# A change to a kernel

A Trainium2 kernel in raw Bass. Each change is traced through the code before it is run; then its result is given, and at the end why.

## The inputs

From the reference program:

~~~python
kernel_name = 'mk_audio_tower_d1_tok_audfeat512_r4_345cf1'
~~~

The reference program's inputs, by name, type and shape:

~~~text
x: float32 [8, 750, 80]
L0_tok_W: float32 [128, 400]
L0_tok_b: float32 [128]
L0_tok_gamma: float32 [128]
L0_tok_beta: float32 [128]
L0_ffn_fc1_w: float32 [512, 128]
L0_ffn_fc1_b: float32 [512]
L0_ffn_fc2_w: float32 [64, 512]
L0_ffn_fc2_b: float32 [64]
~~~

## The kernel

This version passes the check below. Parts that the changes do not touch are left out, as marked.

~~~python
import concourse.bass as bass
from concourse import mybir
from contextlib import ExitStack
FP32 = mybir.dt.float32
F32R = mybir.dt.float32r
FP16 = mybir.dt.float16
U16 = mybir.dt.uint16
ALU = mybir.AluOpType
ACT = mybir.ActivationFunctionType
AXIS = mybir.AxisListType
B, L, D = 8, 750, 80
TAPS = 5
C = 128
HID = 512
T = L - (TAPS - 1)
NP = T // 2
P = 128
EPS = 1e-5
NB = -(-NP // P)
NT = 2 * NB
ROWS = [min(P, NP - P * j) for j in range(NB)]
NPE = NP + 1
TPAD = NP + P * NB
PF = 2 * D
PB = PF - P
SPAN = 3
NPX = L // 2
XROWS = [min(P, NPX - P * j) for j in range(NB)]
XW = P + SPAN * PB
WPAD = D + P + SPAN * PF
X_DMAS = 5
X_BUFS = 3
ON_PE = 2
HB = 2 * PB
KC = HID // P
CH = C // 2
LN_STEPS = 6
WARM_START = 9
WARM_NORM, WARM_Z = 6, 14
CLEAR = 32
SHIFT = -64.0
def tower_kernel(nc, x, tok_w, tok_b, tok_gamma, tok_beta, fc1_w, fc1_b, fc2_w, fc2_b, consts, out):
    ctx = ExitStack()
    with ctx:
        def sb(name, shape, dt=FP32):
            return ctx.enter_context(nc.sbuf_tensor(name, shape, dt))
        def ps(name, shape, dt=FP32):
            return ctx.enter_context(nc.psum_tensor(name, shape, dt))
        def sem(name):
            return ctx.enter_context(nc.semaphore(name))
        warm = sb("warm", [P, 512], FP16)
        interp2 = sb("interp2", [P, P])[:, :]
        half2 = sb("half2", [P, P])[:, :]
        spread = sb("spread", [P, P])[:, :]
        ident = sb("ident", [P, P])[:, :]
        wpad = sb("wpad", [P, WPAD])
        wb = sb("wb", [P, 2, SPAN, PB])
        bias_c = sb("bias_c", [P, 1])
        gamma_c = sb("gamma_c", [P, 1])
        beta_c = sb("beta_c", [P, 1])
        fc1_rows = sb("fc1_rows", [P, KC, C])
        fc1_bias = sb("fc1_bias", [P, KC])
        fc2_rows = sb("fc2_rows", [CH, HID])
        fc2_bias = sb("fc2_bias", [P, 1])
        shift_c = sb("shift_c", [P, 1])
        w_hi = sb("w_hi", [P, 2, SPAN + 1, C], F32R)
        w_lo = sb("w_lo", [P, 2, SPAN + 1, C], F32R)
        w_both = sb("w_both", [P, C], F32R)
        fc1_t = sb("fc1_t", [C, HID])
        fc1_hi = sb("fc1_hi", [P, HID], F32R)
        fc1_lo = sb("fc1_lo", [P, HID], F32R)
        fc2_t = sb("fc2_t", [P, KC, CH])
        xin = [sb(f"xin{v}", [P, NB, XW]) for v in range(X_BUFS)]
        x_halves = sb("x_halves", [P, 2, NB * P], U16)
        xt_halves = sb("xt_halves", [P, 2, NB * P], U16)
        xt = [sb(f"xt{u}", [P, NB * P]) for u in range(2)]
        xa_hi = [sb(f"xa_hi{u}", [P, NPX + 1], F32R) for u in range(2)]
        xa_lo = [sb(f"xa_lo{u}", [P, NPX + 1], F32R) for u in range(2)]
        xb_hi = [sb(f"xb_hi{u}", [SPAN * PB, NPE], F32R) for u in range(2)]
        xb_lo = [sb(f"xb_lo{u}", [SPAN * PB, NPE], F32R) for u in range(2)]
        xb_both = [sb(f"xb_both{u}", [P, NPE], F32R) for u in range(2)]
        y = sb("y", [C, (B - 1) * T + TPAD])
        bn = sb("bn", [C, 2 * B + 1, 6])
        bn_part = sb("bn_part", [C, 2])
        bn_mv = sb("bn_mv", [C, 2])
        bn_var = sb("bn_var", [C, 1])
        bn_rstd = sb("bn_rstd", [C, 1])
        minus_half = sb("minus_half", [P, 2 * NT])
        table_c = sb("table_c", [C, 1])
        bn_mean_neg = sb("bn_mean_neg", [C, 1])
        bn_scale = sb("bn_scale", [C, 1])
        bn_shift = sb("bn_shift", [C, 1])
        h_ch = sb("h_ch", [C, TPAD])
        h_pl = sb("h_pl", [C, 2, NB * P])
        h_halves = sb("h_halves", [C, 2, NT * P], U16)
        ht_halves = sb("ht_halves", [P, 2, NT, C], U16)
        z = [sb(f"z{u}", [P, NT, C + 1]) for u in range(2)]
        z_split = sb("z_split", [P, 2, 2, NB, C], FP16)
        zt = sb("zt", [C, 2, 2, NB * P], FP16)
        e = sb("e", [P, NT, TPAD])
        rden = sb("rden", [P, NT])
        h2 = sb("h2", [P, NT, C])
        n = sb("n", [P, NT, C])
        ln = sb("ln", [P, 2 * NT, 6])
        ln_sum = sb("ln_sum", [P, 2 * NT, 2])
        ln_dif = sb("ln_dif", [P, 2 * NT])
# ... lines 107 to 112 left out
        q = sb("q", [P, NB, C])
        ll2 = sb("ll2", [P, NB, CH])
        ll_hl = sb("ll_hl", [P, NB, 2, CH], F32R)
        ll_t = sb("ll_t", [P, B, NPE], F32R)
        r = sb("r", [P, B, NB, 2, C])
        def h(b, i):
            return r[:, b, i % NB, i // NB, :]
        def h_all(b):
            return r[:, b, :, :, :].rearrange("p j t c -> p t j c")
        g = [sb(f"g{u}", [P, KC, NPE]) for u in range(2)]
        u_sb = [sb(f"u_sb{u}", [P, NB * P]) for u in range(2)]
        change = [sb(f"change{u}", [P, NB, CH]) for u in range(2)]
        fc1_raw = g[0][:, 1:3, :].rearrange("p k n -> p (k n)")[:, 0:HID]
        bank03 = ps("bank03", [P, 4, 512])
        bank45 = ps("bank45", [P, 2, 512])
        bank67 = ps("bank67", [P, 2, 512])
        wt_ps = bank03[:, 0:2, :].rearrange("p a (g c) -> p a g c", c=C)
        fc1t_ps, fold_ps = bank03[:, 2, :], bank45[:, 0, :]
        fc2t_ps = bank03[:, 0, 0:KC * CH]
        xa_ps, xb_ps = bank67[:, 0, 0:NPX], bank67[0:SPAN * PB, 1, 0:NP]
        y_ps = bank45
        s_flat = [bank03[:, 2 * v:2 * v + 2, :].rearrange("p a n -> p (a n)") for v in range(2)]
        mirror_ps = bank67.rearrange("p a n -> p (a n)")
        o_ps = bank45
        h_ps = bank67.rearrange("p a n -> p (a n)")[:, 0:NT * C].rearrange("p (t c) -> p t c", c=C)
        def h0_ps(i):
            bank = bank03[:, i - NB, :] if i >= NB else bank03[:, NB, :] if i == 0 else bank67[:, i - 1, :]
            return bank[:, 0:C]
        zt0_ps = bank03[:, 2:4, 0:NPE]
        ll_ps = bank67[:, 0, 0:NPE]
        f_ps = bank03
        u_ps = bank67
        d_ps = bank45
        d_last_ps = bank03[:, 0:NB, 0:C]
        warm_ps = bank45[:, 1, :]
        ll_last_ps = bank45[:, 1, 0:NPE]
        warm_ok = sem("warm_ok")
        ident_in, cst_in = sem("ident_in"), sem("cst_in")
        bias_in = sem("bias_in")
        w_in = sem("w_in")
        col_in = sem("col_in")
        fc_in = sem("fc_in")
        x_in = [sem(f"x_in{v}") for v in range(X_BUFS)]
        x_halves_ok, xt_in, xt_ok = sem("x_halves_ok"), sem("xt_in"), sem("xt_ok")
        x_clear = sem("x_clear")
        out_done = sem("out_done")
        cleared = sem("cleared")
        wb_ok = sem("wb_ok")
        wt_tr = sem("wt_tr")
        w_hi_ok, w_lo_ok = sem("w_hi_ok"), sem("w_lo_ok")
        w_both_ok = sem("w_both_ok")
        x_tr = sem("x_tr")
        x_hi_ok, x_lo_ok = sem("x_hi_ok"), sem("x_lo_ok")
        xa_tr, xa_hi_ok = sem("xa_tr"), sem("xa_hi_ok")
        y_mm = sem("y_mm")
        y_ok = sem("y_ok")
        y_st = sem("y_st")
        bn_step = sem("bn_step")
        bn_rstd_ok = sem("bn_rstd_ok")
        bn_ok = sem("bn_ok")
        fct_tr = sem("fct_tr")
        fct_ok = sem("fct_ok")
        fold_mm = sem("fold_mm")
        folded_ok = sem("folded_ok")
        fold_ok = sem("fold_ok")
        h_ch_ok = sem("h_ch_ok")
        h_tr = sem("h_tr")
        fc2_ok = sem("fc2_ok")
        h_ok = sem("h_ok")
        h1_ok = sem("h1_ok")
        o_clear = sem("o_clear")
        h_ch_odd_ok, h0_tr = sem("h_ch_odd_ok"), sem("h0_tr")
        st0_ok, ln0_step = sem("st0_ok"), sem("ln0_step")
        rstd0_ok, h_odd_ok = sem("rstd0_ok"), sem("h_odd_ok")
        z0_dve, z0_act = sem("z0_dve"), sem("z0_act")
# ... lines 188 to 216 left out
        change_ok, half_bias_ok, stored_last = sem("change_ok"), sem("half_bias_ok"), sem("stored_last")
        half_in, spread_ok, d_last = sem("half_in"), sem("spread_ok"), sem("d_last")
        block = ctx.enter_context(nc.Block())
        x_v = x.rearrange("b (p two) d -> b p (two d)", two=2)
        out_v = out.rearrange("b (p two) c -> b p (two c)", two=2)
        FULL = P * (NB - 1)
        def tile_cols(i):
            return (i // NB) * NP + (i % NB) * P
        S_END = 512 + NP
        def upper(i):
            return slice(S_END - T + tile_cols(i), S_END)
        def mirror_at(i):
            return 512 if i == NT - 2 else 0
        @block.sync
        def _(sp):
            def load_x(b, u):
                sp.dma_start(xin[u][:, 0:NB - 1, 0:PF], x_v[b, 0:FULL, :].rearrange("(j p) n -> p j n", p=P))\
                  .then_inc(x_in[u], 16)
                sp.dma_start(xin[u][0:XROWS[-1], NB - 1, 0:PF], x_v[b, FULL:NPX, :]).then_inc(x_in[u], 16)
                for s in range(1, SPAN):
                    sp.dma_start(xin[u][:, 0:NB - 1, P + s * PB:P + (s + 1) * PB],
                                 x_v[b, s:s + FULL, P:PF].rearrange("(j p) n -> p j n", p=P)).then_inc(x_in[u], 16)
                at = x_v[b, FULL + 1:FULL + 2, P:PF].offset
                sp.dma_start(xin[u][0:ROWS[-1], NB - 1, PF:XW].rearrange("p (s n) -> p s n", n=PB),
                             bass.AP(tensor=x.tensor, offset=at, ap=[[PF, ROWS[-1]], [PF, SPAN - 1], [1, PB]]))\
                  .then_inc(x_in[u], 16)
            def next_x(b):
                if b >= X_BUFS:
                    sp.wait_ge(x_tr, b - X_BUFS + 1)
                if b - X_BUFS >= ON_PE:
                    sp.wait_ge(x_halves_ok, 2 * (b - X_BUFS - ON_PE + 1))
                load_x(b, b % X_BUFS)
            def transpose_frames(b):
                m = b - ON_PE
                for half in range(2):
                    sp.wait_ge(x_halves_ok, 2 * m + half + 1)
                    if m > 0:
                        sp.wait_ge(xt_ok, m)
                    sp.dma_start_transpose(xt_halves[:, half, :].rearrange("c (j p) -> c j p", p=P),
                                           x_halves[:, half, :]).then_inc(xt_in, 16)
            next_x(0)
            next_x(1)
            sp.dma_start(bias_c[:, :], tok_b.rearrange("(p a) -> p a", a=1)).then_inc(bias_in, 16)
            next_x(2)
            next_x(3)
            transpose_frames(2)
            next_x(4)
            transpose_frames(3)
            sp.dma_start(interp2, consts[:, 0:P]).then_inc(cst_in, 16)
            sp.dma_start(half2, consts[:, P:2 * P]).then_inc(half_in, 16)
            next_x(5)
            transpose_frames(4)
            sp.dma_start(fc1_rows[:, :, :], fc1_w.rearrange("(k p) c -> p k c", p=P)).then_inc(fc_in, 16)
            next_x(6)
            transpose_frames(5)
            sp.dma_start(fc2_rows[:, :], fc2_w).then_inc(fc_in, 16)
            next_x(7)
            transpose_frames(6)
            for col, src in ((gamma_c, tok_gamma), (beta_c, tok_beta)):
                sp.dma_start(col[:, :], src.rearrange("(p a) -> p a", a=1)).then_inc(col_in, 16)
            transpose_frames(7)
            for k in range(KC):
                sp.dma_start(fc1_bias[:, k:k + 1], fc1_b[P * k:P * k + P].rearrange("(p a) -> p a", a=1))\
                  .then_inc(col_in, 16)
            sp.dma_start(fc2_bias[0:CH, :], fc2_b.rearrange("(p a) -> p a", a=1)).then_inc(col_in, 16)
            def transpose_z(b):
                sp.wait_ge(s_mm, NT * b)
                for par in range(2):
                    sp.wait_ge(z_split_ok, 2 * b - 1 + par)
                    sp.dma_start_transpose(zt[:, par, :, :].rearrange("c h (j p) -> c (h j) p", p=P),
                                           z_split[:, par, :, :, :].rearrange("p h j c -> p (h j c)"))\
                      .then_inc(zt_in, 16)
            def transpose_half(k, half):
                sp.wait_ge(h_halves_ok, 2 * k - 1 + half)
                if k > 1:
                    sp.wait_ge(h_merged, k - 1)
                sp.dma_start_transpose(ht_halves[:, half, :, :], h_halves[:, half, :]).then_inc(ht_in, 16)
            def transpose_halves(k):
                for half in range(2):
                    transpose_half(k, half)
            transpose_z(1)
            transpose_halves(1)
            for b in range(2, B):
                if b == 2:
                    transpose_half(b, 0)
                elif b <= B - 3:
                    transpose_halves(b)
                transpose_z(b)
                if b == 2:
                    transpose_half(b, 1)
            def store_blocks(b):
                sp.dma_start(out_v[b, 0:FULL, :].rearrange("(j p) n -> p j n", p=P),
                             r[:, b, 0:NB - 1, :, :].rearrange("p j t c -> p j (t c)")).then_inc(out_done, 16)
            def store_rest(b):
                sp.dma_start(out_v[b, FULL:NP, :],
                             r[0:ROWS[-1], b, NB - 1, :, :].rearrange("p t c -> p (t c)")).then_inc(out_done, 16)
            with sp.Fori(0, B - 1) as b:
                sp.wait_ge(o_ok, b + 1)
                store_blocks(b)
                store_rest(b)
            sp.wait_ge(out_done, 32 * (B - 1))
            sp.wait_ge(stored_last, 32)
        @block.gpsimd
        def _(pool):
            pool.memset(shift_c[:, :], SHIFT).then_inc(cleared, 1)
            pool.memset(minus_half[:, :], -0.5)
            pool.memset(wpad[:, 0:D], 0.0)
            pool.memset(wpad[:, D + TAPS * D:], 0.0).then_inc(cleared, 1)
            for u in range(2):
                pool.memset(xa_hi[u][:, NPX:NPX + 1].bitcast(FP32), 0.0)
                pool.memset(xa_lo[u][:, NPX:NPX + 1].bitcast(FP32), 0.0)
                pool.memset(xb_hi[u][:, NP:NPE].bitcast(FP32), 0.0)
                pool.memset(xb_lo[u][:, NP:NPE].bitcast(FP32), 0.0)
                pool.memset(xb_both[u][:, NP:NPE].bitcast(FP32), 0.0)
            pool.memset(y[:, B * T:], 0.0)
            pool.memset(zt[:, :, :, NPE:], 0.0)
            pool.memset(u_sb[0][:, NPE:], 0.0)
            pool.memset(u_sb[1][:, NPE:], 0.0).then_inc(r_ok, 1)
            for u in range(2):
                pool.memset(z[u][:, :, C:C + 1], 1.0).then_inc(cleared, 1)
            def split_frames(b):
                m, v = b - ON_PE, b % X_BUFS
                pool.wait_ge(x_in[v], 16 * X_DMAS * (b // X_BUFS + 1))
                for half in range(2):
                    if m > 0:
                        pool.wait_ge(xt_in, 32 * (m - 1) + 16 * (half + 1))
                    words = xin[v][:, 0:NB - 1, 0:P].bitcast(U16).rearrange("p j (n two) -> p j n two", two=2)
                    pool.tensor_copy(x_halves[:, half, 0:P * (NB - 1)].rearrange("p (j n) -> p j n", n=P),
                                     words[:, :, :, half])
                    rest = xin[v][0:XROWS[-1], NB - 1, 0:P].bitcast(U16).rearrange("p (n two) -> p n two", two=2)
                    pool.tensor_copy(x_halves[0:XROWS[-1], half, P * (NB - 1):], rest[:, :, half])\
                        .then_inc(x_halves_ok, 1)
            def join_frames(b):
                m, u = b - ON_PE, b % 2
                pool.wait_ge(xt_in, 32 * (m + 1))
                if m > 1:
                    pool.wait_ge(x_lo_ok, b - 1)
                words = xt[u][:, :].bitcast(U16).rearrange("p (n two) -> p n two", two=2)
                for half in range(2):
                    last = pool.tensor_copy(words[:, :, half], xt_halves[:, half, :])
                last.then_inc(xt_ok, 1)
            pool.wait_ge(x_clear, 1)
            split_frames(2)
            for b in range(3, B):
                join_frames(b - 1)
                split_frames(b)
            join_frames(B - 1)
            pool.wait_ge(half_in, 16)
            pool.tensor_tensor(spread, half2, half2, ALU.add).then_inc(spread_ok, 1)
            pool.wait_ge(bn_step, 2)
            pool.tensor_tensor(bn_rstd[:, :], bn_var[:, :], minus_half[:, 0:1], ALU.pow).then_inc(bn_rstd_ok, 1)
            for par in (1, 0):
                lo, hi = NT + NB * par, NT + NB * par + NB
                pool.wait_ge(ln0_step, 5 if par == 1 else 11)
                pool.tensor_tensor(ln_rstd[:, lo:hi], ln_var[:, lo:hi], minus_half[:, 0:NB], ALU.pow)\
                    .then_inc(rstd0_ok, 1)
            pool.wait_ge(folded_ok, 1)
            pool.wait_ge(zt_lo_ok, 1)
            pool.tensor_tensor(fc1_lo[:, :], fc1_raw, fc1_hi[:, :].bitcast(FP32), ALU.subtract)\
                .then_inc(fold_ok, 1)
            def split_h(k):
                pool.wait_ge(h_pl_ok, k)
                if k > 1:
                    pool.wait_ge(ht_in, 32 * (k - 1))
                pairs = h_pl[:, :, :].rearrange("c a n -> c (a n)").bitcast(U16).rearrange("c (n two) -> c n two", two=2)
                for half in range(2):
                    pool.tensor_copy(h_halves[:, half, :], pairs[:, :, half]).then_inc(h_halves_ok, 1)
            def merge_h(k):
                pool.wait_ge(ht_in, 32 * k)
                pairs = h_all(k + 2).bitcast(U16).rearrange("p t j (c two) -> p t j c two", two=2)
                for half in range(2):
                    last = pool.tensor_copy(pairs[:, :, :, :, half],
                                            ht_halves[:, half, :, :].rearrange("p (t j) c -> p t j c", t=2))
                last.then_inc(h_merged, 1)
            def first_power(m):
                pool.wait_ge(ln1_step, LN_STEPS * (m - 1) + 5)
                pool.tensor_tensor(ln_rstd[:, NT:], ln_var[:, NT:], minus_half[:, 0:NT], ALU.pow)\
                    .then_inc(rstd1_ok, 1)
            def second_power(b):
                pool.wait_ge(ln2_step, LN_STEPS * b + 5)
                pool.tensor_tensor(ln_rstd[:, 0:NT], ln_var[:, 0:NT], minus_half[:, 0:NT], ALU.pow)\
                    .then_inc(rstd2_ok, 1)
# ... lines 399 to 411 left out
        def _(pe):
            def keep_warm(products):
                for _ in range(products):
                    nc.tensor.matmul(warm_ps, warm[:, 0:P], warm[:, :], start=True, stop=True)
            def transpose_w(par):
                off = D * (1 - par)
                for s in range(SPAN):
                    nc.tensor.transpose(wt_ps[:, par, s, :], wpad[:, off + PF * s:off + PF * s + P], ident)
                if par == 0:
                    pe.wait_ge(wb_ok, 1)
                nc.tensor.transpose(wt_ps[0:SPAN * PB, par, SPAN, :],
                                    wb[:, par, :, :].rearrange("p s n -> p (s n)"), ident).then_inc(wt_tr, 1)
            def transpose_x(b):
                v = b % X_BUFS
                pe.wait_ge(x_in[v], 16 * X_DMAS * (b // X_BUFS + 1))
                if b > 0:
                    pe.wait_ge(x_lo_ok, b)
                if b < ON_PE:
                    for j in range(NB):
                        last = nc.tensor.transpose(xa_ps[:, P * j:P * j + XROWS[j]], xin[v][0:XROWS[j], j, 0:P],
                                                   ident[0:XROWS[j], 0:XROWS[j]])
                    last.then_inc(xa_tr, 1)
                for j in range(NB):
# ... lines 435 to 437 left out
            def context_products(b, u):
                for par in range(2):
# ... lines 440 to 442 left out
                    for w, (xa, xb), ready in ((w_hi, (xa_hi, xb_hi), x_hi_ok), (w_hi, (xa_lo, xb_lo), x_lo_ok),
                                               (w_lo, (xa_hi, xb_hi), None)):
                        first = isinstance(b, int) and b == 0 and par == 0 and k == 0
                        if par == 0 and ready is not None and not first:
                            pe.wait_ge(ready, b + 1)
                            if b >= ON_PE and ready is x_hi_ok:
                                pe.wait_ge(xa_hi_ok, b + 1)
                        if par == 0 and ready is None and isinstance(b, int) and b == 0:
# ... lines 451 to 490 left out
            pe.wait_ge(cst_in, 16)
            for k in range(KC):
                last = nc.tensor.transpose(fc1t_ps[:, P * k:P * k + P], fc1_rows[:, k, :], ident)
            last.then_inc(ll_tr, 1)
            for k in range(KC):
                last = nc.tensor.transpose(fc2t_ps[:, CH * k:CH * k + CH], fc2_rows[:, P * k:P * k + P],
                                           ident[0:CH, 0:CH])
            last.then_inc(fct_tr, 1)
            pe.wait_ge(fct_ok, 1)
            pe.wait_ge(y_ok, 2 * B - 1)
            nc.tensor.matmul(fold_ps, interp2, fc1_t[:, :], start=True, stop=True).then_inc(fold_mm, 1)
            def transpose_h(b):
                pe.wait_ge(h_ch_ok, b + NB)
                for i in range(NT):
                    at = tile_cols(i)
                    last = nc.tensor.transpose(h_ps[:, i, :], h_ch[:, at:at + P], ident)
                last.then_inc(h_tr, 1)
            def start_attention():
# ... lines 509 to 518 left out
                def transpose_z0(i):
                    par, j = i // NB, i % NB
                    rows = min(P, NPE - P * j)
                    return nc.tensor.transpose(zt0_ps[:, par, P * j:P * j + rows], z[0][0:rows, i, 0:C],
                                               ident[0:rows, 0:rows])
# ... lines 524 to 534 left out
                transpose_h(1)
            def transpose_ll(b, dst):
                pe.wait_ge(ll_lo_ok, b + 1)
                for j in range(NB):
                    rows = min(P, NPE - P * j)
                    last = nc.tensor.transpose(dst[:, P * j:P * j + rows],
                                               ll_hl[0:rows, j, :, :].rearrange("p a c -> p (a c)").bitcast(FP32),
                                               ident[0:rows, 0:rows])
                last.then_inc(ll_tr, 1)
            def upper_scores(b, i):
# ... lines 545 to 551 left out
                if ahead:
                    pe.wait_ge(zt0_odd_ok, 1)
                    for dst, par, cols in rows:
                        nc.tensor.matmul(dst, w_hi_z, zt[:, par, 0, cols], start=True, stop=False)
                    pe.wait_ge(zt_lo_ok, 1)
                for dst, par, cols in rows:
                    if not ahead:
                        nc.tensor.matmul(dst, w_hi_z, zt[:, par, 0, cols], start=True, stop=False)
                    nc.tensor.matmul(dst, w_hi_z, zt[:, par, 1, cols], start=False, stop=False)
                    last = nc.tensor.matmul(dst, w_lo_z, zt[:, par, 0, cols], start=False, stop=True)
                last.then_inc(s_mm, 1)
            def mirror(b, i):
# ... lines 564 to 600 left out
            def hidden(b):
                if b == B - 1:
                    pe.wait_ge(ll_last_ok, 1)
                else:
                    pe.wait_ge(ll_t_ok, b + 2)
                for k in range(KC):
                    if isinstance(b, int) and b == 0:
                        pe.wait_ge(e_ok, B * NT)
                    else:
                        pe.wait_ge(g_ok, KC * b - (KC - 1) + k)
                    rhs = ll_t[:, b, :]
                    nc.tensor.matmul(f_ps[:, k, 0:NPE], fc1_hi[:, P * k:P * k + P], rhs, start=True, stop=False)
                    nc.tensor.matmul(f_ps[:, k, 0:NPE], fc1_lo[:, P * k:P * k + P], rhs, start=False, stop=True)\
                      .then_inc(f_mm, 1)
            def project(b, u):
                if isinstance(b, int) and b < 2:
                    pe.wait_ge(ll_t_ok, B)
                else:
                    pe.wait_ge(u_ok, b - 1)
                for k in range(KC):
                    pe.wait_ge(g_ok, KC * b + k + 1)
                    rows = slice(CH * (k % 2), CH * (k % 2) + CH)
                    last = nc.tensor.matmul(u_ps[rows, u, 0:NPE], fc2_t[:, k, :], g[u][:, k, :],
                                            start=(k < 2), stop=(k >= KC - 2))
                last.then_inc(u_mm, 1)
            def attention(b, u, last=False):
# ... lines 627 to 669 left out
            def transpose_change(b, u):
                pe.wait_ge(u_ok, b + 1)
                if b == 0:
                    pe.wait_ge(h2_ok, 2 * B)
                elif b > 1:
                    pe.wait_ge(change_ok, b - 1)
                for j in range(NB):
                    last = nc.tensor.transpose(d_ps[:, u, C * j:C * j + C], u_sb[u][:, P * j:P * j + P], ident)
                last.then_inc(d_tr, 1)
            def spread_last():
                pe.wait_ge(spread_ok, 1)
                for j in range(NB):
                    pe.wait_ge(u_ok, B + j)
                    nc.tensor.matmul(d_last_ps[:, j, :], u_sb[1][:, P * j:P * j + P], spread, start=True, stop=True)\
                      .then_inc(d_last, 1)
# ... lines 685 to 702 left out
            pe.wait_ge(ll_last_ok, 1)
            transpose_change(5, 1)
            project(6, 0)
            hidden(7)
            transpose_change(6, 0)
            project(7, 1)
            spread_last()
        @block.scalar
        def _(act):
            act.dma_start(ident, consts[:, 2 * P:3 * P]).then_inc(ident_in, 16)
            act.dma_start(wpad[:, D:D + TAPS * D], tok_w).then_inc(w_in, 16)
            act.wait_ge(cleared, 1)
            nc.scalar.activation(table_c[:, :], shift_c[:, :], ACT.Exp)
            nc.scalar.activation(ln_off[:, 0:1], shift_c[:, :], ACT.Copy).then_inc(ll_t_ok, 1)
            def weights_hi(par):
                act.wait_ge(wt_tr, par + 1)
                nc.scalar.activation(w_hi[:, par, 0:SPAN, :], wt_ps[:, par, 0:SPAN, :], ACT.Copy)
                nc.scalar.activation(w_hi[0:SPAN * PB, par, SPAN, :], wt_ps[0:SPAN * PB, par, SPAN, :], ACT.Copy)\
                  .then_inc(w_hi_ok, 1)
            def frames_hi(b, u):
                if b < ON_PE:
                    act.wait_ge(xa_tr, b + 1)
                    nc.scalar.activation(xa_hi[u][:, 0:NPX], xa_ps, ACT.Copy).then_inc(xa_hi_ok, 1)
                else:
                    act.wait_ge(y_mm, 2 * b - 2)
                act.wait_ge(x_tr, b + 1)
                nc.scalar.activation(xb_both[u][0:HB, 0:NP], xb_ps[0:HB, :], ACT.Copy)
                nc.scalar.activation(xb_hi[u][:, 0:NP], xb_ps, ACT.Copy).then_inc(x_hi_ok, 1)
                if b >= ON_PE:
                    act.wait_ge(xt_ok, b - ON_PE + 1)
                    nc.scalar.activation(xa_hi[u][:, 0:NPX], xt[u][:, 0:NPX], ACT.Copy).then_inc(xa_hi_ok, 1)
            def relu(b):
                for par in range(2):
                    act.wait_ge(y_mm, 2 * b + par + 1)
                    nc.scalar.activation(y[:, bass.ds(b * T + par * NP, NP)], y_ps[:, par, 0:NP], ACT.Relu,
                                         bias=bias_c[:, :]).then_inc(y_ok, 1)
            weights_hi(0)
            frames_hi(0, 0)
            act.wait_ge(w_hi_ok, 1)
            for at in (0, HB):
                nc.scalar.activation(w_both[at:at + HB, :], w_hi[0:HB, 0, SPAN, :].bitcast(FP32), ACT.Copy)\
                  .then_inc(w_both_ok, 1)
            weights_hi(1)
            frames_hi(1, 1)
            act.wait_ge(bias_in, 16)
            relu(0)
            for b in range(1, B):
                if b + 1 < B:
                    frames_hi(b + 1, (b + 1) % 2)
                relu(b)
            act.wait_ge(col_in, 16 * (3 + KC))
            act.wait_ge(fct_tr, 1)
            nc.scalar.activation(fc1_t[:, :], fc1t_ps, ACT.Copy).then_inc(fct_ok, 1)
            nc.scalar.activation(fc2_t[:, :, :], fc2t_ps.rearrange("p (k c) -> p k c", c=CH), ACT.Copy, scale=0.5).then_inc(fc2_ok, 1)
            def normalise_channels(b):
                if isinstance(b, int) and b == 1:
                    act.wait_ge(h0_tr, NT)
                else:
                    act.wait_ge(h_tr, b - 1)
                nc.scalar.activation(h_ch[:, :], y[:, bass.ds(b * T, TPAD)], ACT.Identity,
                                     bias=bn_shift[:, :], scale=bn_scale[:, :]).then_inc(h_ch_ok, 1)
            def normalise_halves(k):
                if k > 1:
                    act.wait_ge(h_halves_ok, 2 * k - 2)
                for par in range(2):
                    at = (k + 2) * T + par * NP
                    last = nc.scalar.activation(h_pl[:, par, :], y[:, at:at + NB * P], ACT.Identity,
                                                bias=bn_shift[:, :], scale=bn_scale[:, :])
                last.then_inc(h_pl_ok, 1)
            def copy_h(b):
                act.wait_ge(h_tr, b)
                nc.scalar.activation(h_all(b), h_ps.rearrange("p (t j) c -> p t j c", t=2), ACT.Copy).then_inc(h_ok, 1)
            def exponentials(b, i):
                act.wait_ge(s_mm, NT * b + i + 1)
                if i == 0 and b > 0:
                    act.wait_ge(e0_free, b)
                if i == 1 and b > 0:
                    act.wait_ge(o_mm, 2 * b)
                nc.scalar.activation(e[:, i, tile_cols(i):T], s_flat[i % 2][:, upper(i)],
                                     ACT.Exp, bias=shift_c[:, :]).then_inc(e_ok, 1)
            def copy_mirror(b, i):
                act.wait_ge(mirror_tr, (NT - 1) * b + i + 1)
                rows, at = ROWS[i % NB], mirror_at(i)
                src = mirror_ps[:, at:at + P * (NT - 1 - i)].rearrange("p (k n) -> p k n", n=P)[:, :, 0:rows]
                nc.scalar.activation(e[:, i + 1:NT, tile_cols(i):tile_cols(i) + rows], src, ACT.Copy)\
                  .then_inc(mirror_ok, 1)
            def split_hi(b, u, par):
                act.wait_ge(z_ok, 2 * b - 1 + par)
                nc.scalar.activation(z_split[:, par, 0, :, :], z[u][:, NB * par:NB * par + NB, 0:C], ACT.Copy)\
                  .then_inc(z_hi_ok, 1)
            def second_norm(b, lo=0, hi=NT):
                if lo == 0:
                    act.wait_ge(off_ok, b + 1)
                    act.wait_ge(r_ok, b + 1)
                for i in range(lo, hi):
                    last = nc.scalar.activation(n[:, i, :], h2[:, i, :], ACT.Identity,
                                                bias=ln_off[:, i:i + 1], scale=ln_rstd[:, i:i + 1])
                if hi == NT:
                    last.then_inc(n_ok, 1)
            def copy_ll(b, src):
                act.wait_ge(ll_tr, b + 2)
                nc.scalar.activation(ll_t[:, b, :], src, ACT.Copy).then_inc(ll_t_ok, 1)
            def attention(b, u, last=False):
                exponentials(b, 0)
# ... lines 807 to 836 left out
            def gelu(b, u):
                if b >= 2:
                    act.wait_ge(u_mm, b - 1)
                for k in range(KC):
                    act.wait_ge(f_mm, KC * b + k + 1)
                    nc.scalar.activation(g[u][:, k, :], f_ps[:, k, 0:NPE], ACT.Gelu,
                                         bias=fc1_bias[:, k:k + 1]).then_inc(g_ok, 1)
            def start_attention():
                act.wait_ge(bn_ok, 2)
# ... lines 846 to 857 left out
                act.wait_ge(h_ok, 1)
                act.wait_ge(off0_ok, 1)
                nc.scalar.activation(z[0][:, 2, 0:C], h(0, 2), ACT.Identity,
                                     bias=ln_off[:, 2:3], scale=ln_rstd[:, NT + 2:NT + 3]).then_inc(z0_act, 1)
                act.wait_ge(z0_odd_tr, 1)
                nc.scalar.activation(zt[:, 1, 0, 0:NPE], zt0_ps[:, 1, :], ACT.Copy).then_inc(zt0_odd_ok, 1)
                act.wait_ge(z_tr, 1)
                nc.scalar.activation(zt[:, 0, 0, 0:NPE], zt0_ps[:, 0, :], ACT.Copy).then_inc(zt_hi_ok, 1)
                nc.scalar.activation(fc1_raw, fold_ps, ACT.Copy, scale=2.0).then_inc(folded_ok, 1)
            start_attention()
            attention(0, 0)
            for b in range(1, B - 1):
                attention(b, b % 2)
            attention(B - 1, 1, last=True)
            gelu(2, 0)
            gelu(3, 1)
            second_norm(B - 1)
            gelu(4, 0)
            gelu(5, 1)
            gelu(6, 0)
            gelu(7, 1)
            act.wait_ge(o_ok, B)
            act.dma_start(out_v[B - 1, 0:FULL, :].rearrange("(j p) n -> p j n", p=P),
                          r[:, B - 1, 0:NB - 1, :, :].rearrange("p j t c -> p j (t c)")).then_inc(stored_last, 16)
            act.wait_ge(o_ok, B + 1)
            act.dma_start(out_v[B - 1, FULL:NP, :],
                          r[0:ROWS[-1], B - 1, NB - 1, :, :].rearrange("p t c -> p (t c)")).then_inc(stored_last, 16)
        @block.vector
        def _(dve):
            nc.vector.memset(warm[:, :], 0.0).then_inc(warm_ok, 1)
            nc.vector.memset(fc2_bias[CH:, :], 0.0)
            nc.vector.memset(x_halves[CLEAR * (XROWS[-1] // CLEAR):, :, P * (NB - 1):], 0).then_inc(x_clear, 1)
            dve.wait_ge(w_in, 16)
            dve.wait_ge(cleared, 2)
            for par in range(2):
                at = D * (1 - par) + P
                last = nc.vector.tensor_copy(
                    wb[:, par, :, :], wpad[:, at:at + SPAN * PF].rearrange("p (s n) -> p s n", n=PF)[:, :, 0:PB])
            last.then_inc(wb_ok, 1)
            def frames_lo(b, u):
                if b < ON_PE:
                    dve.wait_ge(xa_hi_ok, b + 1)
                    nc.vector.tensor_tensor(xa_lo[u][:, 0:NPX], xa_ps, xa_hi[u][:, 0:NPX].bitcast(FP32),
                                            ALU.subtract)
                dve.wait_ge(x_hi_ok, b + 1)
                nc.vector.tensor_tensor(xb_both[u][HB:P, 0:NP], xb_ps[0:HB, :],
                                        xb_hi[u][0:HB, 0:NP].bitcast(FP32), ALU.subtract)
                last = nc.vector.tensor_tensor(xb_lo[u][:, 0:NP], xb_ps, xb_hi[u][:, 0:NP].bitcast(FP32), ALU.subtract)
                if b >= ON_PE:
                    dve.wait_ge(xa_hi_ok, b + 1)
                    last = nc.vector.tensor_tensor(xa_lo[u][:, 0:NPX], xt[u][:, 0:NPX],
                                                   xa_hi[u][:, 0:NPX].bitcast(FP32), ALU.subtract)
                last.then_inc(x_lo_ok, 1)
            def channel_stats(b):
                for par in range(2):
                    dve.wait_ge(y_ok, 2 * b + par + 1)
                    nc.vector.bn_stats(bn[:, bass.ds(2 * b + par, 1), :].rearrange("p a s -> p (a s)"),
                                       y[:, bass.ds(b * T + par * NP, NP)]).then_inc(y_st, 1)
            def weights_lo(par):
                dve.wait_ge(w_hi_ok, par + 1)
                nc.vector.tensor_tensor(w_lo[:, par, 0:SPAN, :], wt_ps[:, par, 0:SPAN, :],
                                        w_hi[:, par, 0:SPAN, :].bitcast(FP32), ALU.subtract)
                nc.vector.tensor_tensor(w_lo[0:SPAN * PB, par, SPAN, :], wt_ps[0:SPAN * PB, par, SPAN, :],
                                        w_hi[0:SPAN * PB, par, SPAN, :].bitcast(FP32), ALU.subtract)\
                  .then_inc(w_lo_ok, 1)
# ... lines 923 to 930 left out
            EARLY = (2 * B - 2) * NP / 2.0
# ... lines 932 to 941 left out
            dve.wait_ge(y_st, 2 * B)
            dve.wait_ge(col_in, 16 * (3 + KC))
            dve.wait_ge(bn_early, 4)
            nc.vector.bn_aggr(bn_mv[:, :], bn[:, 2 * B - 2:, :].rearrange("p a s -> p (a s)")).then_inc(bn_step, 1)
            dve.wait_ge(bn_step, 1)
            nc.vector.tensor_scalar(bn_var[:, :], bn_mv[:, 1:2], EPS, None, ALU.add).then_inc(bn_step, 1)
            nc.vector.tensor_scalar(bn_mean_neg[:, :], bn_mv[:, 0:1], -1.0, None, ALU.mult)
            nc.vector.tensor_scalar(fc2_bias[:, :], fc2_bias[:, :], 0.5, None, ALU.mult).then_inc(half_bias_ok, 1)
            dve.wait_ge(bn_rstd_ok, 1)
            nc.vector.tensor_tensor(bn_scale[:, :], bn_rstd[:, :], gamma_c[:, :], ALU.mult).then_inc(bn_ok, 1)
            dve.wait_ge(bn_ok, 1)
            nc.vector.tensor_scalar(bn_shift[:, :], bn_scale[:, :], bn_mean_neg[:, :], beta_c[:, :],
                                    ALU.mult, ALU.add).then_inc(bn_ok, 1)
            def add_attention(b, u):
# ... lines 956 to 971 left out
            def first_stats(b):
                if isinstance(b, int) and b == 1:
                    dve.wait_ge(h1_ok, 1)
                elif isinstance(b, int) and b == 2:
                    dve.wait_ge(h_ok, 2)
                else:
                    dve.wait_ge(h_merged, b - 2)
                for i in range(NT):
                    last = nc.vector.bn_stats(ln[:, NT + i, :], h(b, i))
                last.then_inc(st1_ok, 1)
# ... lines 982 to 997 left out
            def second_moments(b):
                moments(0, b, st2_ok, ln2_step)
            def first_moments(b):
                moments(NT, b - 1, st1_ok, ln1_step)
            def second_offsets(b):
                dve.wait_ge(rstd2_ok, b + 1)
                nc.vector.scalar_tensor_tensor(ln_off[:, :], ln_mean[:, 0:NT], -1.0, ln_rstd[:, 0:NT],
                                               ALU.mult, ALU.mult).then_inc(off_ok, 1)
# ... lines 1006 to 1018 left out
            def form_z(b, u):
                if not (isinstance(b, int) and b < 2):
                    dve.wait_ge(o_mm, 2 * b - 2)
                dve.wait_ge(rstd1_ok, b)
                for par in range(2):
                    for i in range(NB * par, NB * par + NB):
                        last = nc.vector.tensor_scalar(z[u][:, i, 0:C], h(b, i), ln_mean[:, NT + i:NT + i + 1],
                                                       ln_rstd[:, NT + i:NT + i + 1], ALU.subtract, ALU.mult)
                    last.then_inc(z_ok, 1)
            def split_lo(b, u):
                for par in range(2):
                    dve.wait_ge(z_hi_ok, 2 * b - 1 + par)
                    nc.vector.tensor_tensor(z_split[:, par, 1, :, :], z[u][:, NB * par:NB * par + NB, 0:C],
                                            z_split[:, par, 0, :, :], ALU.subtract).then_inc(z_split_ok, 1)
            def residual(b):
                nc.vector.tensor_tensor(r[:, b, :, :, :].rearrange("p j t c -> p t j c"),
                                        h2[:, :, :].rearrange("p (t j) c -> p t j c", t=2),
                                        n[:, :, :].rearrange("p (t j) c -> p t j c", t=2), ALU.add).then_inc(r_ok, 1)
            def prepare(b):
                first_stats(b)
                first_moments(b)
            def attention(b, u, last=False):
                add_attention(b - 1, 1 - u)
                second_moments(b - 1)
                if not last:
                    form_z(b + 1, 1 - u)
                second_offsets(b - 1)
                if not last:
                    split_lo(b + 1, 1 - u)
                if not (isinstance(b, int) and b + 2 >= B):
                    prepare(b + 2)
                band(b - 1)
                residual(b - 1)
            def first_attention():
                dve.wait_ge(h_tr, 1)
                nc.vector.tensor_copy(h_all(1), h_ps.rearrange("p (t j) c -> p t j c", t=2)).then_inc(h1_ok, 1)
                dve.wait_ge(folded_ok, 1)
                nc.vector.memset(o_ps[P - CLEAR:P, :, 0:NB * (C + 1)], 1.0).then_inc(o_clear, 1)
                prepare(1)
                form_z(1, 1)
                split_lo(1, 1)
                prepare(2)
# ... lines 1061 to 1065 left out
                def stats(i, turn):
                    dve.wait_ge(h0_tr, turn)
                    nc.vector.bn_stats(ln[:, NT + i, :], h0_ps(i)).then_inc(st0_ok, 1)
# ... lines 1069 to 1088 left out
                def normalise(i):
                    nc.vector.tensor_scalar(z[0][:, i, 0:C], h(0, i), ln_mean[:, NT + i:NT + i + 1],
                                            ln_rstd[:, NT + i:NT + i + 1], ALU.subtract, ALU.mult).then_inc(z0_dve, 1)
# ... lines 1092 to 1129 left out
            def band_change(b, u):
# ... lines 1131 to 1138 left out
                for cols in ((slice(0, NPE),) if b < B - 1 else [slice(P * j, min(P * j + P, NPE)) for j in range(NB)]):
                    nc.vector.scalar_tensor_tensor(u_sb[u][:, cols], u_ps[:, u, cols], fc2_bias[:, :],
                                                   ll_t[:, b, cols].bitcast(FP32), ALU.add, ALU.subtract)\
                      .then_inc(u_ok, 1)
            def finish(b, u):
                dve.wait_ge(d_tr, b + 1)
                dve.wait_ge(r_ok, b + 2)
                if b >= 2:
                    dve.wait_ge(o_ok, b - 1)
                dv = d_ps[:, u, 0:NB * C].rearrange("p (j k c) -> p j c k", k=2, c=CH)
                nc.vector.tensor_reduce(change[u][:, :, :], dv, AXIS.X, ALU.add).then_inc(change_ok, 1)
                dve.wait_ge(change_ok, b + 1)
# ... lines 1151 to 1155 left out
            def finish_last():
                dve.wait_ge(r_ok, B + 1)
                for j in range(NB):
                    dve.wait_ge(d_last, j + 1)
                    rv = r[:, B - 1, j, :, :]
                    last = nc.vector.tensor_tensor(rv, d_last_ps[:, j, :].unsqueeze(1).broadcast_to(rv.shape), rv, ALU.add)
                    if j >= NB - 2:
                        last.then_inc(o_ok, 1)
# ... lines 1164 to 1186 left out
_INS = ['x', 'L0_tok_W', 'L0_tok_b', 'L0_tok_gamma', 'L0_tok_beta', 'L0_ffn_fc1_w', 'L0_ffn_fc1_b',
        'L0_ffn_fc2_w', 'L0_ffn_fc2_b']
def _shape_constants():
    import numpy as np
    pos = np.linspace(0.0, 1.0, C, dtype=np.float32) * np.float32(CH - 1)
    i0 = np.clip(np.floor(pos).astype(np.int32), 0, CH - 2)
    w = pos - i0.astype(np.float32)
    a = np.zeros((C, CH), np.float32)
    a[np.arange(C), i0] += np.float32(1.0) - w
    a[np.arange(C), i0 + 1] += w
    half = np.zeros((CH, C), np.float32)
    half[np.arange(C) // 2, np.arange(C)] = 0.5
    return np.concatenate([a, a, np.concatenate([half, half], 0), np.eye(P, dtype=np.float32)], 1)
def kernel(**inputs):
    import numpy as _np
# ... lines 1202 to 1209 left out
    for name, a in arrays.items():
        args.append(nc.dram_tensor(name, a.shape, _mybir.dt.from_np(a.dtype), kind="ExternalInput").ap())
    args.append(nc.dram_tensor("out", (B, T, C), _mybir.dt.float32, kind="ExternalOutput").ap())
# ... lines 1213 to 1216 left out
~~~

## The check

Each version is built for the chip and then run in the instruction-level simulator with its race detector on. The run must end, and the outputs must be finite and agree with the reference within bounds. A version can fail by a data race, a semaphore race, a deadlock, NaN or inf, wrong values, a read of memory that it has not written, or a refusal by the build. The simulator fills memory that was never written with NaN and refuses most reads of bytes that still belong to an earlier tile.

## Change 1, to the kernel above

~~~diff
--- before.py
+++ after.py
@@ -71,8 +71,8 @@
         fc1_lo = sb("fc1_lo", [P, HID], F32R)
         fc2_t = sb("fc2_t", [P, KC, CH])
         xin = [sb(f"xin{v}", [P, NB, XW]) for v in range(X_BUFS)]
-        x_halves = sb("x_halves", [P, 2, NB * P], U16)
-        xt_halves = sb("xt_halves", [P, 2, NB * P], U16)
+        x_halves = sb("x_halves", [P, 2, 2, NB * P], U16)
+        xt_halves = sb("xt_halves", [P, 2, 2, NB * P], U16)
         xt = [sb(f"xt{u}", [P, NB * P]) for u in range(2)]
         xa_hi = [sb(f"xa_hi{u}", [P, NPX + 1], F32R) for u in range(2)]
         xa_lo = [sb(f"xa_lo{u}", [P, NPX + 1], F32R) for u in range(2)]
@@ -248,12 +248,11 @@
                 load_x(b, b % X_BUFS)
             def transpose_frames(b):
                 m = b - ON_PE
-                for half in range(2):
-                    sp.wait_ge(x_halves_ok, 2 * m + half + 1)
-                    if m > 0:
-                        sp.wait_ge(xt_ok, m)
-                    sp.dma_start_transpose(xt_halves[:, half, :].rearrange("c (j p) -> c j p", p=P),
-                                           x_halves[:, half, :]).then_inc(xt_in, 16)
+                sp.wait_ge(x_halves_ok, 2 * m + 2)
+                if m > 1:
+                    sp.wait_ge(xt_ok, m - 1)
+                sp.dma_start_transpose(xt_halves[:, b % 2, :, :].rearrange("c a (j p) -> c (a j) p", p=P),
+                                       x_halves[:, b % 2, :, :].rearrange("p a n -> p (a n)")).then_inc(xt_in, 16)
             next_x(0)
             next_x(1)
             sp.dma_start(bias_c[:, :], tok_b.rearrange("(p a) -> p a", a=1)).then_inc(bias_in, 16)
@@ -263,7 +262,6 @@
             next_x(4)
             transpose_frames(3)
             sp.dma_start(interp2, consts[:, 0:P]).then_inc(cst_in, 16)
-            sp.dma_start(half2, consts[:, P:2 * P]).then_inc(half_in, 16)
             next_x(5)
             transpose_frames(4)
             sp.dma_start(fc1_rows[:, :, :], fc1_w.rearrange("(k p) c -> p k c", p=P)).then_inc(fc_in, 16)
@@ -272,13 +270,8 @@
             sp.dma_start(fc2_rows[:, :], fc2_w).then_inc(fc_in, 16)
             next_x(7)
             transpose_frames(6)
-            for col, src in ((gamma_c, tok_gamma), (beta_c, tok_beta)):
-                sp.dma_start(col[:, :], src.rearrange("(p a) -> p a", a=1)).then_inc(col_in, 16)
+            sp.dma_start(half2, consts[:, P:2 * P]).then_inc(half_in, 16)
             transpose_frames(7)
-            for k in range(KC):
-                sp.dma_start(fc1_bias[:, k:k + 1], fc1_b[P * k:P * k + P].rearrange("(p a) -> p a", a=1))\
-                  .then_inc(col_in, 16)
-            sp.dma_start(fc2_bias[0:CH, :], fc2_b.rearrange("(p a) -> p a", a=1)).then_inc(col_in, 16)
             def transpose_z(b):
                 sp.wait_ge(s_mm, NT * b)
                 for par in range(2):
@@ -335,31 +328,31 @@
             for u in range(2):
                 pool.memset(z[u][:, :, C:C + 1], 1.0).then_inc(cleared, 1)
             def split_frames(b):
-                m, v = b - ON_PE, b % X_BUFS
+                m, v, u = b - ON_PE, b % X_BUFS, b % 2
                 pool.wait_ge(x_in[v], 16 * X_DMAS * (b // X_BUFS + 1))
+                if m > 1:
+                    pool.wait_ge(xt_in, 16 * (m - 1))
                 for half in range(2):
-                    if m > 0:
-                        pool.wait_ge(xt_in, 32 * (m - 1) + 16 * (half + 1))
                     words = xin[v][:, 0:NB - 1, 0:P].bitcast(U16).rearrange("p j (n two) -> p j n two", two=2)
-                    pool.tensor_copy(x_halves[:, half, 0:P * (NB - 1)].rearrange("p (j n) -> p j n", n=P),
+                    pool.tensor_copy(x_halves[:, u, half, 0:P * (NB - 1)].rearrange("p (j n) -> p j n", n=P),
                                      words[:, :, :, half])
                     rest = xin[v][0:XROWS[-1], NB - 1, 0:P].bitcast(U16).rearrange("p (n two) -> p n two", two=2)
-                    pool.tensor_copy(x_halves[0:XROWS[-1], half, P * (NB - 1):], rest[:, :, half])\
+                    pool.tensor_copy(x_halves[0:XROWS[-1], u, half, P * (NB - 1):], rest[:, :, half])\
                         .then_inc(x_halves_ok, 1)
             def join_frames(b):
                 m, u = b - ON_PE, b % 2
-                pool.wait_ge(xt_in, 32 * (m + 1))
+                pool.wait_ge(xt_in, 16 * (m + 1))
                 if m > 1:
                     pool.wait_ge(x_lo_ok, b - 1)
                 words = xt[u][:, :].bitcast(U16).rearrange("p (n two) -> p n two", two=2)
                 for half in range(2):
-                    last = pool.tensor_copy(words[:, :, half], xt_halves[:, half, :])
+                    last = pool.tensor_copy(words[:, :, half], xt_halves[:, u, half, :])
                 last.then_inc(xt_ok, 1)
             pool.wait_ge(x_clear, 1)
             split_frames(2)
             for b in range(3, B):
+                split_frames(b)
                 join_frames(b - 1)
-                split_frames(b)
             join_frames(B - 1)
             pool.wait_ge(half_in, 16)
             pool.tensor_tensor(spread, half2, half2, ALU.add).then_inc(spread_ok, 1)
@@ -731,6 +724,12 @@
                 if b >= ON_PE:
                     act.wait_ge(xt_ok, b - ON_PE + 1)
                     nc.scalar.activation(xa_hi[u][:, 0:NPX], xt[u][:, 0:NPX], ACT.Copy).then_inc(xa_hi_ok, 1)
+            def load_columns(k):
+                act.dma_start(fc1_bias[:, k:k + 1], fc1_b[P * k:P * k + P].rearrange("(p a) -> p a", a=1))\
+                   .then_inc(col_in, 16)
+                if k < 3:
+                    dst, src = ((gamma_c[:, :], tok_gamma), (beta_c[:, :], tok_beta), (fc2_bias[0:CH, :], fc2_b))[k]
+                    act.dma_start(dst, src.rearrange("(p a) -> p a", a=1)).then_inc(col_in, 16)
             def relu(b):
                 for par in range(2):
                     act.wait_ge(y_mm, 2 * b + par + 1)
@@ -750,6 +749,8 @@
                 if b + 1 < B:
                     frames_hi(b + 1, (b + 1) % 2)
                 relu(b)
+                if 2 <= b < 2 + KC:
+                    load_columns(b - 2)
             act.wait_ge(col_in, 16 * (3 + KC))
             act.wait_ge(fct_tr, 1)
             nc.scalar.activation(fc1_t[:, :], fc1t_ps, ACT.Copy).then_inc(fct_ok, 1)
@@ -886,7 +887,7 @@
         def _(dve):
             nc.vector.memset(warm[:, :], 0.0).then_inc(warm_ok, 1)
             nc.vector.memset(fc2_bias[CH:, :], 0.0)
-            nc.vector.memset(x_halves[CLEAR * (XROWS[-1] // CLEAR):, :, P * (NB - 1):], 0).then_inc(x_clear, 1)
+            nc.vector.memset(x_halves[CLEAR * (XROWS[-1] // CLEAR):, :, :, P * (NB - 1):], 0).then_inc(x_clear, 1)
             dve.wait_ge(w_in, 16)
             dve.wait_ge(cleared, 2)
             for par in range(2):
~~~

### Trace

1. The diff, in order.
- `x_halves` and `xt_halves` gain a slot dimension: `[P, 2, 2, NB * P]`, U16.
- `transpose_frames`: one DMA per batch element instead of two. It waits on `x_halves_ok` and `xt_ok`, and adds 16 to `xt_in`.
- The `half2` load moves behind `transpose_frames(6)`. The seven column loads leave the sync queue.
- `split_frames` and `join_frames` use slot `b % 2`, with new `xt_in` counts. The pool loop now runs the split before the join.
- `load_columns(k)` is new on the scalar queue and adds to `col_in`.
- The vector `memset` of `x_halves` covers both slots.

2. Constants: T = 746, NP = 373, NB = 3, NT = 6, NPX = 375, XROWS = [128, 128, 119], ON_PE = 2. Frames b = 2..7 give m = 0..5. Each halves buffer grows by 1536 bytes a partition, 3072 in all. The large printed buffers (`y` 23916, `r` 24576, `e` 18168, `ll_t` 11968, `g` 11968, `xin` 8064 and the rest) come to about 186 KB, well under the roughly 208 KiB available. Space is no problem.

3. Is the single transpose well formed? The source `"p a n -> p (a n)"` is [128, 768]. The destination `"c a (j p) -> c (a j) p"` is [128, 6, 128]; a has stride 384 = 3 * 128, so a and j merge evenly. The dtype is 2 bytes, there are 128 partitions, and each slot starts at a multiple of 1536 bytes. Block (a, j) goes to columns 384a + 128j, where `xt_halves[:, u, half, :]` reads it. Values and layout agree.

4. Is everything the transpose reads written? The split fills columns 0..255 on all rows and 256..383 on rows 0..118. The memset starts at 32 * (119 // 32) = 96 and covers rows 96..127 of columns 256..383 for both slots and both halves. Rows 119..127 stay zero. `pool.wait_ge(x_clear, 1)` orders the overlap on rows 96..118. Closed.

5. Slot reuse, taking each count at face value. Split m = 2 (b = 4) overwrites slot 0 after `pool.wait_ge(xt_in, 16 * (m - 1))` = 16, meant as transpose 0. Transpose m = 2 overwrites `xt_halves` slot 0 after `sp.wait_ge(xt_ok, m - 1)` = 1, which is join 0. Split m = 5 waits for 64, meant as transposes 0..3, and transpose 5 waits for `xt_ok` 4, which is join 3. The numbers are right if `xt_in` rises transpose by transpose.

6. Does `xt_in` rise that way? First trips on pool: split(2) brings `x_halves_ok` to 2; split(3) has m = 1, so it skips the `xt_in` wait and brings `x_halves_ok` to 4; then join(2) executes `pool.wait_ge(xt_in, 16 * (m + 1))` = 16.
On sync: transpose_frames(2) waits for 2 and issues. `next_x(4)` waits for `x_tr` 2 only. transpose_frames(3) waits for `x_halves_ok` 4 and, with m = 1, has no `xt_ok` wait. Nothing there waits for transpose 0 to land, so transposes 0 and 1 can be in flight together, each adding 16 to the same `xt_in`.

7. Can join(2)'s wait for 16 be met by a mixture? The only thing transpose 1 needs is split(3), which sits ahead of join(2) in pool order, so transpose 1 may be issued before join(2)'s wait is met. The Trainium skill's DMA page says completion is not FIFO per issuing engine, that each participating SDMA engine posts its own +1, and that a wait can pass early when two DMAs in flight share one semaphore. Thus 16 may combine increments of both transposes, and join(2) may read slot 0 of `xt_halves` before transpose 0 has finished. Being on the same sync queue does not order them.

8. Middle trip: split(5), m = 3, waits for 32; join(4), m = 2, waits for 48. transpose_frames(5) needs `x_halves_ok` 8 (split(5), before join(4)) and `xt_ok` 2 (join(3), also before join(4)). So transpose m = 3 can be in flight beside m = 2 while pool waits for 48. The last join, b = 7, waits for 96 = 6 * 16, the full total, and is sound. Joins 2..6 all have the flaw. Split(4)'s wait for 16 has the same ambiguity.

9. Was this excluded before? The removed code had `xt_ok >= m` in front of every transpose with m > 0, and the join waited for 32 * (m + 1). A new pair could start only after the join of the previous pair. The apparently partial waits in the old split came after a join that had already seen the full count. The relaxed `xt_ok` wait and the reordered loop together remove that exclusion.

10. Deadlock? Split(5) needs `next_x(5)`: `x_tr` 3 and `x_halves_ok` 2, both reachable. Split(7) needs `next_x(7)`: `x_tr` 5, which needs `x_lo_ok` 4 and hence `xt_ok` 2, from join(3) earlier on pool. transpose_frames(5) ahead of it needs `xt_ok` 2 and split(5). Join(4) needs `x_lo_ok` 3, supplied after `xt_ok` 1. No cycle shows in the printed lines.

11. The column loads. k = 0..3 gives four `fc1_bias` DMAs plus gamma, beta and `fc2_bias`, seven in all. Both consumers wait for 16 * (3 + KC) = 112, the full total. `fc2_bias[0:CH]` is disjoint from the memset of `fc2_bias[CH:]`. The vector scale of `fc2_bias` follows the 112 wait. Sound.

12. `half2`: one DMA, `half_in` 16, and pool reads it after join(7). The load is issued before transpose_frames(7), so it does not block. The remaining DMAs on scalar are plain, and all printed transposes stay on the sync stream, so there is no crossbar conflict between streams.

13. Parts of context_products, transpose_x, start_attention, attention, moments and others are left out; none is needed for the waits on `xt_in`.

14. Weighing: layout, space, initialisation, column counts and progress close. The open fault is `xt_in`, shared by two transposes in flight with intermediate waits between them. Its first occurrence is join(2)'s wait for 16. The consequent stale read is also a data race, but the wait comes first and is the root. The forecast is a semaphore race; the remaining doubt is whether the detector treats transposes of one queue as ordered.

Verdict before the run: it fails with a semaphore race (chance of passing: 27 in 100).

### Result

The version failed with a semaphore race.

~~~text
SemaphoreRace: SP (I-83) increments semaphore 111:xt_in from 16 to 32 and is not ordered after Pool (I-252)'s wait for it >= 16, which can be met by SP (I-75) (incremented it to 16) and also by this update: on hardware the wait may pass after either.
~~~

## Trying a fix

Steps 6 and 7 found this: the message's SP I-75 and I-83 are transposes m = 0 and 1, and Pool I-252 is the wait for 16 on `xt_in`. One semaphore per slot is needed; step 8's later waits and `split_frames` need the same mend.

~~~diff
--- before.py
+++ after.py
@@ -154,5 +154,6 @@
         fc_in = sem("fc_in")
         x_in = [sem(f"x_in{v}") for v in range(X_BUFS)]
-        x_halves_ok, xt_in, xt_ok = sem("x_halves_ok"), sem("xt_in"), sem("xt_ok")
+        x_halves_ok, xt_ok = sem("x_halves_ok"), sem("xt_ok")
+        xt_in = [sem(f"xt_in{u}") for u in range(2)]
         x_clear = sem("x_clear")
         out_done = sem("out_done")
@@ -253,5 +254,5 @@
                     sp.wait_ge(xt_ok, m - 1)
                 sp.dma_start_transpose(xt_halves[:, b % 2, :, :].rearrange("c a (j p) -> c (a j) p", p=P),
-                                       x_halves[:, b % 2, :, :].rearrange("p a n -> p (a n)")).then_inc(xt_in, 16)
+                                       x_halves[:, b % 2, :, :].rearrange("p a n -> p (a n)")).then_inc(xt_in[b % 2], 16)
             next_x(0)
             next_x(1)
@@ -332,5 +333,5 @@
                 pool.wait_ge(x_in[v], 16 * X_DMAS * (b // X_BUFS + 1))
                 if m > 1:
-                    pool.wait_ge(xt_in, 16 * (m - 1))
+                    pool.wait_ge(xt_in[u], 16 * (m // 2))
                 for half in range(2):
                     words = xin[v][:, 0:NB - 1, 0:P].bitcast(U16).rearrange("p j (n two) -> p j n two", two=2)
@@ -342,5 +343,5 @@
             def join_frames(b):
                 m, u = b - ON_PE, b % 2
-                pool.wait_ge(xt_in, 16 * (m + 1))
+                pool.wait_ge(xt_in[u], 16 * (m // 2 + 1))
                 if m > 1:
                     pool.wait_ge(x_lo_ok, b - 1)
~~~

Transpose m + 2 is the next to raise a slot's semaphore, and it waits for `xt_ok` at m + 1, given by the join that waited for transpose m. Splits m = 2..5 wait for 16, 16, 32, 32, joins m = 0..5 for 16, 16, 32, 32, 48, 48. One semaphore more should fit. The remaining risks are a left-out use of `xt_in` and a second race hidden behind the first; both look small. Chance of passing: 88 in 100.

The patched version passed the check.

The run confirms that the split semaphore removes the reported race and that no second race was hidden; left-out lines did not break it (not run on a chip). The patch cures the fault: each join waits for its own slot's full total. It gives up one more semaphore and keeps both slots, the reordered pool loop and the overlap of neighbouring transposes. The hunk in `split_frames` was not tested alone. A semaphore per slot is one cure and not the only one: `sp.wait_ge(xt_ok, m)` before each transpose with m > 0 would also order the increments, but it would give up the overlap of neighbouring transposes.

## Why change 1 failed

The deciding rule is the one from the Trainium skill's DMA page quoted in step 7: one semaphore shared by two DMAs in flight does not tell which of them has landed. Before the change, `sp.wait_ge(xt_ok, m)` held a new pair of transposes behind the previous join, which had waited for `32 * (m + 1)`. On a chip `join_frames(2)` could read `xt_halves` before it has landed (not run).

The trace in hindsight. The forecast was right. Steps 6 and 7 decided it: they put `split_frames(3)` ahead of `join_frames(2)` and applied the shared-semaphore rule to its wait. Step 8's counts for the middle trip and step 11's 112 for `col_in` hold when recounted. The result settles step 14's doubt for this wait: the detector does not treat the increments of two transposes of one queue on one semaphore as ordered. In the patched version the stale read of step 14 is closed as well, since each join waits for the full count of its own slot. Step 13 took it that no left-out line bears on `xt_in`; the passing run fits that.

To carry over. When a change double-buffers a DMA destination and loosens the wait before the next DMA, check whether two DMAs can now be in flight on one semaphore while a consumer waits for less than their sum. If so, either give each slot its own semaphore or order the next DMA. On each semaphore, an increment that a `wait_ge` does not count, that the waiting engine has not already waited for, and that could help to meet the wait in place of a counted one, must be ordered after that wait, or after the increments that the wait counts. The reuse of the slot's bytes must still be ordered after the consumer's reads.
